# A change to a kernel

A Trainium2 kernel in raw Bass. Each change is traced through the code before it is run; then its result is given, and at the end why.

## The inputs

From the reference program:

~~~python
kernel_name = 'mk_cond_seq_d4_seqx_r8_6aba9f'
~~~

The reference program's inputs, by name, type and shape:

~~~text
x: float32 [2, 512, 128]
itok_B_0_15: int32 [2]
condB_theta: float32 [2]
condB_phi: float32 [2]
itok_B_34_63: int32 [2]
fside_Bx16xSxS_0: float32 [2, 16, 512, 512]
itok_B_6_14: int32 [2]
mask_Bx1xSxS_bk0: bool [2, 1, 512, 512]
L0_cond_down_W: float32 [32, 128]
L0_cond_down_b: float32 [32]
L0_cond_up_W: float32 [128, 32]
L0_cond_up_b: float32 [128]
L0_cond_expert_W: float32 [16, 32, 32]
L0_cond_expert_b: float32 [16, 32]
L0_cond_domain_emb: float32 [16, 32]
L0_cond_ln_gamma: float32 [128]
L0_cond_ln_beta: float32 [128]
L2_cond_W_ada: float32 [128, 256]
L2_cond_b_ada: float32 [256]
L2_cond_Wq: float32 [128, 128]
L2_cond_bq: float32 [128]
L2_cond_Wk: float32 [128, 128]
L2_cond_bk: float32 [128]
L2_cond_Wv: float32 [128, 128]
L2_cond_bv: float32 [128]
L2_cond_Wo: float32 [128, 128]
L2_cond_bo: float32 [128]
L2_cond_W1: float32 [128, 512]
L2_cond_b1: float32 [512]
L2_cond_W2: float32 [512, 128]
L2_cond_b2: float32 [128]
L2_cond_g2: float32 [128]
L2_cond_beta2: float32 [128]
L3_cond_ln_g: float32 [128]
L3_cond_ln_b: float32 [128]
L3_cond_subj_emb: float32 [32, 64]
L3_cond_hyp_w1: float32 [64, 128]
L3_cond_hyp_b1: float32 [128]
L3_cond_hyp_w2: float32 [128, 128]
L3_cond_hyp_b2: float32 [128]
L3_cond_sty_w1: float32 [128, 64]
L3_cond_sty_b1: float32 [64]
L3_cond_sty_w2: float32 [64, 256]
L3_cond_sty_b2: float32 [256]
L3_cond_router_w: float32 [128, 8]
L3_cond_exp_w1: float32 [8, 128, 512]
L3_cond_exp_b1: float32 [8, 512]
L3_cond_exp_w2: float32 [8, 512, 128]
L3_cond_exp_b2: float32 [8, 128]
~~~

## The kernel

This version passes the check below. Parts that the changes do not touch are left out, as marked.

~~~python
import math
from contextlib import ExitStack
import numpy as np
import concourse.bass as bass
from concourse import mybir
from concourse.alu_op_type import AluOpType as ALU
F32 = mybir.dt.float32
BF16 = mybir.dt.bfloat16
F32R = mybir.dt.float32r
I32 = mybir.dt.int32
U8 = mybir.dt.uint8
ACT = mybir.ActivationFunctionType
AX_X = mybir.AxisListType.X
P = 128
B, S, D = 2, 512, 128
TOK = B * S
NT = TOK // P
QT = S // P
A = 32
E0 = 16
NH, DH = 16, 8
HG = 4
NG = B * NH // HG
FF = 512
FT = FF // P
NE = 8
SUBJ, SE = 32, 64
VW = DH + 1
PARTS = 3
PRODUCTS = 8
UNITS = NG * QT
RING = 6
LAG = 5
LN_EPS = 1e-5
MASKED = -1e30
ROUND = 1.5 * 2.0 ** 23
TWO_PI = (6.28125, 0.00193500518798828125, 2 * math.pi - 6.28125 - 0.00193500518798828125)
PI_BELOW = 3.1415925
EARLY = (("ident", P), ("freq", 1), ("iota16", E0), ("row", 1), ("down", A))
LATE = (("w_ada", 2 * D), ("b_ada", 2), ("wq", D), ("wk", D), ("wv", D), ("wo", D), ("bq", 1), ("bk", 1),
        ("g2", 1), ("beta2", 1), ("ln_g", 1), ("ln_b", 1), ("router", NE), ("hyp_w2", D), ("hyp_b1", 1),
        ("hyp_b2", 1), ("sty_w1", D // 2), ("sty_b2", 2), ("b1", FT), ("exp_b1", NE * FT), ("w1", FF), ("w2", FF))
PACK32 = (("expert_w", E0 * A), ("expert_b", E0), ("emb", E0), ("down_b", 1), ("subj", SE), ("eye", A))
PACK64 = (("hyp_w1", D), ("sty_b1", 1), ("sty_w2", 2 * D))
ROWS = (("gamma", D), ("beta", D), ("bv", D), ("bo", D), ("b2", D))
(TURN_CTX0, TURN_CTX1, TURN_BACK, PROJECT, TURN_H, FF1_0, FF1_1, FF1_2, FF1_3, FF2, TURN_H3, ROUTE, TURN_GATES,
 GATED_BIAS) = STEPS = range(14)
FINISH_AT = (43, 45, 47, 49, 53, 56, 58, 60, 62, 64, 67, 69)
POOL_RESTS = (2, 3)
FINISH = {at: step for step, at in enumerate(FINISH_AT)}
def width(columns):
    return sum(n for _, n in columns)
def columns_of(tile, columns):
    out, at = {}, 0
    for name, n in columns:
        out[name] = tile[:, at:at + n]
        at += n
    return out
def build(nc, x_t, early_d, late_d, pack32_d, up_d, pack64_d, rows_d, ids_d, ang_d, bias_d, mask_d,
          w1_d, w2_d, eb2_d, out_d):
    with ExitStack() as ctx:
        def sb(name, shape, dt=F32):
            return ctx.enter_context(nc.sbuf_tensor(name, shape, dt))
        def sem(name):
            return ctx.enter_context(nc.semaphore(name))
        def sems(name, n=B):
            return [sem(f"{name}{i}") for i in range(n)]
        bank = [ctx.enter_context(nc.psum_tensor(f"bank{i}", [P, 512], F32)) for i in range(8)]
        score_ps, turned_ps, ctx_ps, aux_ps = bank[0:4], bank[4:6], bank[6], bank[7]
        q_dram = nc.dram_tensor("q_parts", (B, PRODUCTS, D, S), BF16).ap()
        k_dram = nc.dram_tensor("k_parts", (B, PRODUCTS, D, S), BF16).ap()
# ... lines 72 to 84 left out
        k_st = sb("k_st", [P, NH // HG, 2, S], BF16)
        v_all = sb("v_all", [P, NG, QT, HG, VW])
        v_st = sb("v_st", [P, 2, QT, HG, 32])
        mask = sb("mask", [P, NT, S], U8)
        mask_bf = sb("mask_bf", [P, QT, S], BF16)
        diag_masked = sb("diag_masked", [P, P], BF16)
        ctx_t = sb("ctx_t", [P, NH // HG, S])
        row_max = sb("row_max", [P, RING * HG])
        all_masked = sb("all_masked", [P, 3, NT])
        xt = sb("xt", [P, TOK])
        xn = sb("xn", [P, NT, D])
# ... lines 96 to 119 left out
        with ExitStack() as scope:
            def shared(name, shape, dt=F32):
                return scope.enter_context(nc.sbuf_tensor(name, shape, dt))
# ... lines 123 to 147 left out
        def rounded(ap):
            return ap.bitcast(F32R)
# ... lines 150 to 190 left out
        def wait(eng, semaphore, value):
            if value > 0:
                eng.wait_ge(semaphore, value)
        def chained(eng, semaphore):
            count = [0]
            def link(instruction):
                count[0] += 1
                instruction.then_inc(semaphore, 1)
                eng.wait_ge(semaphore, count[0])
            return link
        def half(b):
            return slice(QT * b, QT * b + QT)
        def tokens(b):
            return slice(S * b, S * b + S)
        def seeded_by_vector(unit, j):
            if j == 2:
                return unit % 2 == 1 if unit < UNITS // B else 2 * unit >= FINISH_AT[TURN_H]
            return j == 0
        def seeded_by_tensor(unit, j):
            return j == 3 and unit >= UNITS // B
# ... lines 211 to 220 left out
        def _(sp):
# ... lines 222 to 230 left out
            def load_bias(unit):
                group, tile, slot = unit // QT, unit % QT, unit % RING
                sp.dma_start(ring[:, slot, :, :],
                             bias_d[group, :, tile * P:(tile + 1) * P, :].rearrange("h p k -> p h k")
                             ).then_inc(bias_in[slot], 16)
            def write_parts(b):
                for level, arrived in enumerate((part_hi, part_mid, part_lo)):
                    for kind, dram in enumerate((q_dram, k_dram)):
                        sp.wait_ge(arrived, 2 * b + kind + 1)
                        rows_of = (range(PARTS * level, min(PARTS * level + PARTS, PRODUCTS)) if kind == 0
                                   else range(level, PRODUCTS, PARTS))
                        dest = dram[b, rows_of.start:rows_of.stop:rows_of.step]
                        source = parts[b][:, kind, level:level + 1, :].to_broadcast([P, len(rows_of), S])
                        sp.dma_start(dest.rearrange("r d s -> d r s"), source).then_inc(stacks_out[b], 16)
            def load_stack(group):
                b, g = group // (NH // HG), group % (NH // HG)
                for stack, dram in ((q_st, q_dram), (k_st, k_dram)):
                    source = dram[b].rearrange("r (g h c t) s -> g h r c (t s)", g=NH // HG, h=2, c=DH)
                    for h in range(2):
                        sp.dma_start(stack[64 * h:64 * h + 64, g, :, :].rearrange("p t s -> p (t s)"),
                                     source[g, h]).then_inc(stack_in[g], 16)
# ... lines 252 to 262 left out
            for u in range(RING, UNITS):
# ... lines 264 to 266 left out
                if (u + RING) % QT == 0 and NH // HG <= group < NG:
                    sp.wait_ge(qk_done, HG * QT * (group - NH // HG + 1))
                    load_stack(group)
            sp.wait_ge(pv_done, QT * (NG - 1))
            for e in range(NE):
                sp.dma_start(w_e[:, e, 0, :], w1_d[e]).then_inc(experts_in[e], 16)
# ... lines 273 to 279 left out
        def _(pool):
# ... lines 281 to 287 left out
            link(pool.tensor_scalar(trig_k, trig_x, 1 / (2 * math.pi), ROUND, ALU.mult, ALU.add))
            link(pool.tensor_scalar(trig_k, trig_k, ROUND, 0.0, ALU.subtract, ALU.add))
            for part in TWO_PI:
                link(pool.tensor_scalar(trig[:, 0:6], trig_k, -part, 0.0, ALU.mult, ALU.add))
                link(pool.tensor_tensor(trig_x, trig_x, trig[:, 0:6], ALU.add))
            link(pool.tensor_scalar(trig_x, trig_x, PI_BELOW, -PI_BELOW, ALU.min, ALU.max))
            link(pool.tensor_scalar(trig_k, trig_x, 0.0, 2.0, ALU.max, ALU.mult))
            link(pool.tensor_tensor(trig_k, trig_x, trig_k, ALU.subtract))
            link(pool.tensor_scalar(trig_k, trig_k, math.pi / 2, 0.0, ALU.add, ALU.add))
            link(pool.tensor_copy(trig[0:SE, 0:2], trig_x[0:SE, 0:2]))
# ... lines 298 to 303 left out
            def quads(ap):
                return ap.rearrange("p (i q e) -> p i q e", q=2, e=2)
# ... lines 306 to 320 left out
            def inverse_root(b, n):
                pool.wait_ge(var_ready[b], n + 1)
                pool.tensor_tensor(rstd[:, half(b)], rstd[:, half(b)], minus_half[:, :], ALU.pow
                                   ).then_inc(rstd_ready[b], 1)
            def swap(b):
                pool.wait_ge(norm_ready[b], 1)
                z = zn[:, half(b), :].rearrange("p t (i e) -> p t i e", e=2)
                o = swapped[:, half(b), :].rearrange("p t (i e) -> p t i e", e=2)
                w = rot_b[:, b:b + 1, :].to_broadcast([P, QT, D]).rearrange("p t (i e) -> p t i e", e=2)
                for e in range(2):
                    last = pool.tensor_tensor(o[:, :, :, e], z[:, :, :, 1 - e], w[:, :, :, e], ALU.mult)
                last.then_inc(swap_done, 1)
# ... lines 333 to 338 left out
            pool.wait_ge(in_mask, 16)
            pool.tensor_scalar(diag_masked[:, :], ident, MASKED, 0.0, ALU.mult, ALU.add)
            pool.tensor_copy(mask_bf[:, :, :], mask[:, half(1), :]).then_inc(mask_bf_ready, 1)
            def shift(unit, j):
                slot, n = unit % RING, (unit % RING) * HG + j
                pool.wait_ge(sum_done, HG * unit + j + 1)
                pool.tensor_scalar(ring[:, slot, j, :], ring[:, slot, j, :], -1.0, row_max[:, n:n + 1],
                                   ALU.mult, ALU.add).then_inc(shift_done, 1)
            def finish(b, step):
                if step in (PROJECT, FF2):
                    inverse_root(b, 2 if step == PROJECT else 3)
                if step == TURN_H3:
                    pool.wait_ge(t_var[b], 1)
                    pool.tensor_tensor(t_coef[:, 0, b:b + 1], t_coef[:, 0, b:b + 1], minus_half[:, 0:1], ALU.pow
                                       ).then_inc(t_rstd[b], 1)
            for s in range(UNITS + LAG):
                for j in range(HG):
                    if s < UNITS:
                        shift(s, j)
                    if j % 2 and 2 * s + j // 2 - 1 in FINISH:
                        finish(0, FINISH[2 * s + j // 2 - 1])
            def rests(e):
                for layer in range(2):
                    pool.wait_ge(w_hi_ready, 2 * e + layer + 1)
                    pool.tensor_tensor(rounded(w_rest[:, e, layer, :]), w_e[:, e, layer, :], w_hi[:, e, layer, :],
                                       ALU.subtract).then_inc(w_ready, 1)
            rests(0)
            rests(1)
            for c in range(B * NE):
                for f in POOL_RESTS:
                    pool.wait_ge(hid_hi_ready, c * FT + f + 1)
                    pool.tensor_tensor(rounded(hid_rest[:, c % 2, f, :]), hid[:, c % 2, f, :],
                                       hid_hi[:, c % 2, f, :], ALU.subtract).then_inc(pool_hid_ready, 1)
                if c + 2 < NE:
                    rests(c + 2)
                for step in STEPS[2 * c:2 * c + 2]:
                    finish(1, step)
        @block.scalar
        def _(act):
            act.dma_start(ids_i[:, :], ids_d.partition_broadcast(P)).then_inc(in_ids, 16)
            act.dma_start(angles[:, :], ang_d.partition_broadcast(P)).then_inc(in_angles, 16)
            act.dma_start(pack32[:, :], pack32_d).then_inc(in_p32, 16)
            act.wait_ge(in_p32, 16)
            for b in range(B):
                act.wait_ge(down_done, b + 1)
                act.activation(ad_h[:, tokens(b)], bank[b][0:A, :], ACT.Gelu, bias=W32["down_b"]
                               ).then_inc(gelu_ready, 1)
            act.wait_ge(trig_ready, 1)
            act.activation(trig, trig, ACT.Sin).then_inc(sin_done, 1)
            act.wait_ge(sin_done, 1)
            act.activation(silu_e, trig[:, 0:2], ACT.Exp, scale=-1.0).then_inc(silu_exp_done, 1)
            def root(b, n):
                act.wait_ge(var_ready[b], n + 1)
                act.activation(rstd[:, half(b)], rstd[:, half(b)], ACT.Sqrt).then_inc(rstd_ready[b], 1)
# ... lines 393 to 406 left out
            def affine(b):
                act.wait_ge(turned[b], 1)
                act.wait_ge(ada_ready, 1)
                act.activation(xt[:, tokens(b)], bank[(0, 4)[b]][:, :], ACT.Identity, bias=ada[:, 2 + b:3 + b],
                               scale=ada[:, b:b + 1]).then_inc(affine_done[b], 1)
            def split(b, level, arrived, done):
                for kind in range(2):
                    act.wait_ge(arrived, 2 * b + kind + 1)
                    act.activation(parts[b][:, kind, level, :], qk_f[b][:, 2 * kind + level, :], ACT.Copy
                                   ).then_inc(done, 1)
# ... lines 417 to 429 left out
            def seed(unit, j):
                if unit == 0:
                    act.wait_ge(primed, 1)
                    act.wait_ge(in_mask, 16)
                else:
                    act.wait_ge(sum_done, HG * (unit - 1) + j + 1)
                act.activation(score_ps[j][:, :], mask[:, unit // (NG // B * QT) * QT + unit % QT, :], ACT.Copy,
                               scale=MASKED).then_inc(seeded[j], 1)
            def exp(unit, j):
                group, qt = unit // QT, unit % QT
                if qt == 0 and j == 0:
                    wait(act, pv_done, QT * (group - 1))
                if unit == QT and j == 0:
                    act.wait_ge(stacks_out[1], 16 * 2 * PARTS)
                act.wait_ge(tr_done, HG * unit + j + 1)
                act.activation(probs[:, group % 2, j, :, qt * P:(qt + 1) * P],
                               turned_ps[j % 2][:, :].rearrange("p (k q) -> p k q", k=QT),
                               ACT.Exp, scale=-1.0).then_inc(exp_done, 1)
            def copy_ctx(group):
                act.wait_ge(pv_done, QT * (group + 1))
                if group >= NG // B:
                    act.wait_ge(ctx_turned[0], 2)
                act.activation(ctx_t[:, group % (NG // B), :], ctx_ps[:, :], ACT.Copy).then_inc(ctx_copied, 1)
            def finish(b, step):
                if step == TURN_BACK:
                    act.wait_ge(ctx_back[b], 1)
                    wait(act, wo_done[0], b)
                    act.activation(ctx_nt[:, :], aux_ps[:, :], ACT.Copy).then_inc(ctx_back_copied[b], 1)
                if step in (TURN_H, TURN_H3):
                    scale, offset = (L["g2"], L["beta2"]) if step == TURN_H else (L["ln_g"], L["ln_b"])
                    act.wait_ge(turned[b], 2 if step == TURN_H else 3)
                    act.activation(h_t[:, :], aux_ps[:, :], ACT.Identity, bias=offset, scale=scale
                                   ).then_inc(affine_done[b], 1)
                if step in (FF1_0, FF1_1, FF1_2, FF1_3):
                    f = step - FF1_0
                    act.wait_ge(ff1_done[b], f + 1)
                    wait(act, ff_ready[b], f - 1)
                    act.activation(ff_g[:, f % 2, :], aux_ps[:, :], ACT.Tanh, bias=b1_tanh[:, f:f + 1], scale=0.851)
                    wait(act, ff2_done[0], b)
                    act.activation(ff_a[:, f, :], aux_ps[:, :], ACT.Identity, bias=b1_half[:, f:f + 1], scale=0.5
                                   ).then_inc(ff_half[b], 1)
                if step == ROUTE:
                    act.wait_ge(route_in[b], 1)
                    act.wait_ge(tr_done, HG * UNITS)
                    act.activation(rounded(h3_parts[:, b, 0, :]), h3_t[:, tokens(b)], ACT.Copy).then_inc(h3_hi[b], 1)
                    act.wait_ge(logit_max[b], 1)
                    act.activation(route[:, 1, half(b), :], route[:, 0, half(b), :], ACT.Exp).then_inc(logit_exp[b], 1)
                if step == TURN_GATES:
                    act.wait_ge(comb_t_ready[b], 1)
                    wait(act, gate_done, NE * b)
                    act.activation(rounded(gates[:, 0, :]), comb_t[:, tokens(b)], ACT.Copy).then_inc(gates_hi[b], 1)
            for j in range(HG):
                if not seeded_by_vector(0, j):
                    seed(0, j)
            for s in range(UNITS + LAG):
                if s % QT == 1 and s >= 2 * QT:
                    copy_ctx(s // QT - 2)
                for j in range(HG):
                    if 1 <= s <= UNITS:
                        exp(s - 1, j)
                    if s + 1 < UNITS and not seeded_by_vector(s + 1, j) and not seeded_by_tensor(s + 1, j):
                        seed(s + 1, j)
                    if j % 2 and 2 * s + j // 2 - 1 in FINISH:
                        finish(0, FINISH[2 * s + j // 2 - 1])
                if s % QT == 2 and s // QT < NG:
                    group = s // QT
                    wait(act, pv_done, QT * (group - 1))
                    act.wait_ge(v_ready, group // (NG // B) + 1)
                    act.wait_ge(v_pad, 1)
                    act.activation(v_st[:, group % 2, :, :, 0:VW].rearrange("p k h c -> p (k h) c"),
                                   v_all[:, group, :, :, :].rearrange("p k h c -> p (k h) c"),
                                   ACT.Copy).then_inc(v_staged, 1)
            copy_ctx(NG - 1)
            def high_parts(e):
                act.wait_ge(experts_in[e], 32)
                act.wait_ge(pv_done, QT * NG)
                for layer in range(2):
                    act.activation(rounded(w_hi[:, e, layer, :]), w_e[:, e, layer, :], ACT.Copy
                                   ).then_inc(w_hi_ready, 1)
            def copy_gate(c):
                act.wait_ge(gate_done, c + 1)
                wait(act, hid_gated, (c - 1) * FT)
                act.activation(gate[:, c % 2, :], bank[6][:, :], ACT.Copy).then_inc(gate_copied, 1)
            def hidden(c):
                for f in range(FT):
                    act.wait_ge(hid_gated, c * FT + f + 1)
                    if f in POOL_RESTS:
                        act.activation(hid[:, c % 2, f, :], hid[:, c % 2, f, :], ACT.Relu).then_inc(hid_relu, 1)
                        act.wait_ge(hid_relu, c * len(POOL_RESTS) + POOL_RESTS.index(f) + 1)
                    act.activation(rounded(hid_hi[:, c % 2, f, :]), hid[:, c % 2, f, :], ACT.Relu
                                   ).then_inc(hid_hi_ready, 1)
            def copy_y(b):
                act.wait_ge(down_e_done, NE * (b + 1))
                wait(act, y_turned[0], b)
                act.activation(y_t[:, :], bank[4 + b][:, :], ACT.Copy).then_inc(y_copied[b], 1)
            high_parts(0)
            high_parts(1)
            for step in STEPS[len(FINISH_AT):]:
                finish(0, step)
            copy_gate(0)
            for c in range(B * NE):
                if c + 2 < NE:
                    high_parts(c + 2)
                if c + 1 < B * NE:
                    copy_gate(c + 1)
                hidden(c)
                if c == NE:
                    copy_y(0)
                for step in STEPS[2 * c:2 * c + 2]:
                    finish(1, step)
            copy_y(1)
        @block.tensor
        def _(pe):
            def turn(b, dest):
                for t in range(QT):
                    last = pe.transpose(dest[:, t * P:(t + 1) * P], zn[:, QT * b + t, :], ident)
                last.then_inc(turned[b], 1)
            pe.wait_ge(in_early, 16)
# ... lines 548 to 619 left out
            def turn_scores(unit, j):
                pe.wait_ge(shift_done, HG * unit + j + 1)
                wait(pe, exp_done, HG * unit + j - 1)
                for k in range(QT):
                    last = pe.transpose(turned_ps[j % 2][:, k * P:(k + 1) * P],
                                        ring[:, unit % RING, j, k * P:(k + 1) * P], ident)
                last.then_inc(tr_done, 1)
            def values(group, k):
                if k == 0:
                    pe.wait_ge(exp_done, HG * QT * (group + 1))
                    pe.wait_ge(v_staged, group + 1)
                    wait(pe, ctx_copied, group)
                for j in range(HG):
                    last = pe.matmul(ctx_ps[32 * j:32 * j + 32, :], v_st[:, group % 2, k, j, :],
                                     probs[:, group % 2, j, k, :], start=(k == 0), stop=(k == QT - 1))
                last.then_inc(pv_done, 1)
            def finish(b, step):
                if step in (TURN_CTX0, TURN_CTX1):
                    part = step - TURN_CTX0
                    pe.wait_ge(ctx_copied, NG // B * (b + 1))
                    wait(pe, ctx_scaled[b], part)
                    wait(pe, base_added[0], b)
                    kept = ident.rearrange("p (h c) -> p h c", c=32)[:, :, 0:VW]
                    for t in range(2):
                        at = (2 * part + t) * P
                        for g in range(NH // HG):
                            to = (t * (NH // HG) + g) * HG * VW
                            last = pe.matmul(aux_ps[:, to:to + HG * VW].rearrange("p (h c) -> p h c", c=VW),
                                             ctx_t[:, g, at:at + P], kept, start=True, stop=True)
                    last.then_inc(ctx_turned[b], 1)
                if step == TURN_BACK:
                    pe.wait_ge(ctx_scaled[b], 2)
                    for t in range(QT):
                        last = pe.transpose(aux_ps[:, t * P:(t + 1) * P], ctx_n[:, t, :], ident)
                    last.then_inc(ctx_back[b], 1)
                if step == PROJECT:
                    pe.wait_ge(ctx_back_copied[b], 1)
                    for t in range(QT):
                        at, dest = (QT * b + t) * P, aux_ps[:, t * P:(t + 1) * P]
                        pe.matmul(dest, xt[:, at:at + P], ident, start=True, stop=False)
                        last = pe.matmul(dest, ctx_nt[:, t * P:(t + 1) * P], L["wo"], start=False, stop=True)
                    last.then_inc(wo_done[b], 1)
                if step in (TURN_H, TURN_H3):
                    pe.wait_ge(norm_ready[b], 3 if step == TURN_H else 4)
                    turn(b, aux_ps)
                if step in (FF1_0, FF1_1, FF1_2, FF1_3):
                    f = step - FF1_0
                    pe.wait_ge(affine_done[b], 2)
                    wait(pe, ff_half[b], f)
                    pe.matmul(aux_ps[:, :], L["w1"][:, f * P:(f + 1) * P], h_t[:, :], start=True, stop=True
                              ).then_inc(ff1_done[b], 1)
                if step == FF2:
                    pe.wait_ge(ff_ready[b], FT)
                    for t in range(QT):
                        for f in range(FT):
                            last = pe.matmul(aux_ps[:, t * P:(t + 1) * P], ff_a[:, f, t * P:(t + 1) * P],
                                             L["w2"][:, f * P:(f + 1) * P], start=(f == 0), stop=(f == FT - 1))
                    last.then_inc(ff2_done[b], 1)
                if step == ROUTE:
                    pe.wait_ge(route_in[b], 1)
                    for t in range(QT):
                        last = pe.matmul(aux_ps[:, t * NE:(t + 1) * NE], h3_t[:, (QT * b + t) * P:(QT * b + t + 1) * P],
                                         L["router"], start=True, stop=True)
                    last.then_inc(logits_done[b], 1)
                if step == TURN_GATES:
                    pe.wait_ge(comb_ready[b], 1)
                    for t in range(QT):
                        last = pe.transpose(aux_ps[0:NE, t * P:(t + 1) * P], route[:, 11, QT * b + t, :], ident)
                    last.then_inc(comb_turned[b], 1)
                if step == GATED_BIAS:
                    pe.wait_ge(comb_t_ready[b], 1)
                    pe.wait_ge(in_eb2, 16)
                    for t in range(QT):
                        last = pe.matmul(aux_ps[:, t * P:(t + 1) * P], comb_t[:, (QT * b + t) * P:(QT * b + t + 1) * P],
                                         eb2[:, :], start=True, stop=True)
                    last.then_inc(eb2_done[b], 1)
            pe.wait_ge(qk_float, 4)
            pe.wait_ge(v_ready, 2)
            for s in range(UNITS + LAG):
                for j in (0, 2):
                    if s < UNITS:
                        score(s, j)
                        score(s, j + 1)
                    if 1 <= s <= UNITS:
                        turn_scores(s - 1, j)
                        turn_scores(s - 1, j + 1)
                    if j == 2 and s >= LAG:
                        values((s - LAG) // QT, (s - LAG) % QT)
                    if 2 * s + j // 2 in FINISH:
                        finish(0, FINISH[2 * s + j // 2])
            def product(out, w, w_rest, x, x_rest, first, last):
                pe.matmul(out, rounded(w), rounded(x), start=first, stop=False)
                pe.matmul(out, rounded(w_rest), rounded(x), start=False, stop=False)
                return pe.matmul(out, rounded(w), rounded(x_rest), start=False, stop=last)
            def spread_gates(c):
                b, e = c // NE, c % NE
                pe.wait_ge(gates_ready[b], 1)
                pe.wait_ge(eight_ready, 1)
                wait(pe, gate_copied, c)
                row = rounded(eight[:, e:e + 1]).to_broadcast([NE, P])
                pe.matmul(bank[6][:, :], row, rounded(gates[:, 0, :]), start=True, stop=False)
                pe.matmul(bank[6][:, :], row, rounded(gates[:, 1, :]), start=False, stop=True).then_inc(gate_done, 1)
            def layer1(c):
                b, e = c // NE, c % NE
                pe.wait_ge(h3_ready[b], 1)
                pe.wait_ge(w_ready, 2 * e + 1)
                if c == 0:
                    pe.wait_ge(sum_done, HG * UNITS)
                for f in range(FT):
                    wait(pe, hid_gated, (c - 1) * FT + f + 1)
                    cols = slice(f * P, (f + 1) * P)
                    product(bank[f][:, :], w_hi[:, e, 0, cols], w_rest[:, e, 0, cols], h3_parts[:, b, 0, :],
                            h3_parts[:, b, 1, :], True, True).then_inc(up_e_done, 1)
            def layer2(c):
                b, e = c // NE, c % NE
                pe.wait_ge(w_ready, 2 * e + 2)
                for f in range(FT):
                    if f in POOL_RESTS:
                        pe.wait_ge(pool_hid_ready, c * len(POOL_RESTS) + POOL_RESTS.index(f) + 1)
                    else:
                        pe.wait_ge(hid_ready, c * (FT - len(POOL_RESTS)) + f + 1)
                    cols = slice(f * P, (f + 1) * P)
                    last = product(bank[4 + b][:, :], w_hi[:, e, 1, cols], w_rest[:, e, 1, cols], hid_hi[:, c % 2, f, :],
                                   hid_rest[:, c % 2, f, :], e == 0 and f == 0, e == NE - 1 and f == FT - 1)
                last.then_inc(down_e_done, 1)
            def turn_out(b):
                pe.wait_ge(y_copied[b], 1)
                for t in range(QT):
                    last = pe.transpose(bank[4 + b][:, t * P:(t + 1) * P], y_t[:, t * P:(t + 1) * P], ident)
                last.then_inc(y_turned[b], 1)
            layer1(0)
            finish(0, TURN_GATES)
            spread_gates(0)
            finish(0, GATED_BIAS)
            pe.wait_ge(exp_done, HG * UNITS)
            spread_gates(1)
            for c in range(B * NE):
                if c + 1 == NE:
                    spread_gates(NE)
                if c + 1 < B * NE:
                    layer1(c + 1)
                if c + 2 < B * NE and c + 2 != NE:
                    spread_gates(c + 2)
                if c == NE:
                    turn_out(0)
                for step in STEPS[2 * c:2 * c + 1]:
                    finish(1, step)
                layer2(c)
                for step in STEPS[2 * c + 1:2 * c + 2]:
                    finish(1, step)
            turn_out(1)
        @block.vector
        def _(dve):
# ... lines 773 to 777 left out
            dve.tensor_copy(trig_x[:, 2:6], angles[:, :]).then_inc(ids_ready, 1)
            link(dve.tensor_scalar(dom, id_f[:, 0:2], 0.0, float(E0 - 1), ALU.max, ALU.min))
            link(dve.tensor_tensor(valid, dom, id_f[:, 0:2], ALU.is_equal))
            dve.wait_ge(in_early, 16)
            dve.wait_ge(in_p32, 16)
            for b in range(B):
                link(dve.tensor_scalar(hot[:, b, :], C["iota16"][0:A, :], dom[0:A, b:b + 1], None, ALU.is_equal))
                link(dve.tensor_tensor(sel_prod[:, b, :, :],
                                       W32["expert_w"].rearrange("a (o e) -> a o e", e=E0),
                                       hot[:, b:b + 1, :].to_broadcast([A, A, E0]), ALU.mult))
                link(dve.tensor_reduce(sel_w[:, b, :], sel_prod[:, b, :, :], AX_X, ALU.add))
                link(dve.tensor_tensor(sel_w[:, b, :], sel_w[:, b, :], W32["eye"], ALU.subtract))
                dve.scalar_tensor_tensor(sel_w[:, b, :], sel_w[:, b, :], valid[0:A, b:b + 1], W32["eye"],
                                         ALU.mult, ALU.add).then_inc(sel_ready, 1)
                dve.tensor_tensor(hot_prod[:, 2 * b, :], W32["expert_b"], hot[:, b, :], ALU.mult)
                link(dve.tensor_tensor(hot_prod[:, 2 * b + 1, :], W32["emb"], hot[:, b, :], ALU.mult))
                link(dve.tensor_reduce(emb_b[:, 2 * b:2 * b + 2], hot_prod[:, 2 * b:2 * b + 2, :], AX_X, ALU.add))
                link(dve.scalar_tensor_tensor(emb_b[:, 2 * b:2 * b + 1], emb_b[:, 2 * b:2 * b + 1],
                                              valid[0:A, b:b + 1], emb_b[:, 2 * b + 1:2 * b + 2],
                                              ALU.mult, ALU.add))
            link(dve.tensor_scalar(wrap, id_f[:, 4:6], 0.0, float(SUBJ), ALU.is_lt, ALU.mult))
            link(dve.tensor_tensor(style_cmp, id_f[:, 4:6], wrap, ALU.add))
            link(dve.tensor_scalar(style_cmp, style_cmp, 0.0, float(SUBJ - 1), ALU.max, ALU.min))
            dve.tensor_scalar(style_hot, style_cmp, C["row"], None, ALU.is_equal).then_inc(hyp_in, 1)
            def expert_out(b):
                dve.wait_ge(expert_done, b + 1)
                dve.tensor_scalar(ad_e[0:A, tokens(b)], bank[2 + b][0:A, :], emb_b[:, 2 * b:2 * b + 1],
                                  None, ALU.add).then_inc(expert_ready, 1)
            def moments_of(b, source=xn[:, :, :], first=0):
                for t in range(QT * b, QT * b + QT):
                    last = dve.bn_stats(stats[:, t, :], source[:, t - QT * b + first, :])
                link(last)
                for t in range(QT * b, QT * b + QT):
                    last = dve.bn_aggr(moments[:, t, :], stats[:, t, :])
                link(last)
                dve.tensor_scalar(rstd[:, half(b)], moments[:, half(b), 1], LN_EPS, None, ALU.add
                                  ).then_inc(var_ready[b], 1)
            def normalise(b, n):
                dve.wait_ge(rstd_ready[b], n + 1)
                if n < 2:
                    link(dve.reciprocal(rstd[:, half(b)], rstd[:, half(b)]))
                for t in range(QT * b, QT * b + QT):
                    source = tiles_of(bank[4 + b])[:, t - QT * b, :] if n == 0 else xn[:, t, :]
                    last = dve.tensor_scalar(zn[:, t, :], source, moments[:, t, 0:1], rstd[:, t:t + 1],
                                             ALU.subtract, ALU.mult)
                last.then_inc(norm_ready[b], 1)
            def tiles_of(ps):
                return ps[:, :].rearrange("p (t d) -> p t d", t=QT)
            def adapter_out(b):
                dve.wait_ge(up_done, b + 1)
                moments_of(b, tiles_of(bank[4 + b]))
            def rotate(b):
                dve.wait_ge(norm_ready[b], 1)
                dve.wait_ge(rot_ready, b + 1)
                link(dve.tensor_tensor(xn[:, half(b), :], zn[:, half(b), :],
                                       rot_a[:, b:b + 1, :].to_broadcast([P, QT, D]), ALU.mult))
                link(dve.tensor_tensor(xn[:, half(b), :], xn[:, half(b), :],
                                       rot_c[:, b:b + 1, :].to_broadcast([P, QT, D]), ALU.add))
                dve.wait_ge(swap_done, b + 1)
                link(dve.tensor_tensor(xn[:, half(b), :], xn[:, half(b), :], swapped[:, half(b), :], ALU.add))
                moments_of(b, first=QT * b)
            def q_and_k(b):
                for kind, (bias, scale) in enumerate(((L["bq"], 1 / math.sqrt(DH)), (L["bk"], 1.0))):
                    dve.wait_ge(qk_proj, 2 * b + kind + 1)
                    dve.tensor_scalar(qk_f[b][:, 2 * kind, :], bank[((2, 3), (5, 6))[b][kind]][:, :], bias, scale,
                                      ALU.add, ALU.mult).then_inc(qk_float, 1)
            def split(b, level, arrived, done):
                for kind in range(2):
                    dve.wait_ge(arrived, 2 * b + kind + 1)
                    dest = parts[b][:, kind, 2, :] if level else qk_f[b][:, 2 * kind + 1, :]
                    dve.tensor_tensor(dest, qk_f[b][:, 2 * kind + level, :], parts[b][:, kind, level, :],
                                      ALU.subtract).then_inc(done, 1)
            def values_of(b):
                dve.wait_ge(v_pad, 2)
                dve.wait_ge(v_proj, b + 1)
                for k in range(QT):
                    last = dve.tensor_tensor(
                        v_all[:, (NH // HG) * b:(NH // HG) * (b + 1), k, :, 0:DH],
                        bank[(1, 7)[b]][:, k * P:(k + 1) * P].rearrange("p (g h c) -> p g h c", g=NH // HG, h=HG),
                        R["bv"].rearrange("p (g h c) -> p g h c", g=NH // HG, h=HG), ALU.add)
                last.then_inc(v_ready, 1)
# ... lines 859 to 888 left out
            def seed(unit, j):
                if unit == 0:
                    dve.wait_ge(primed, 1)
                    dve.wait_ge(in_mask, 16)
                else:
                    dve.wait_ge(sum_done, HG * (unit - 1) + j + 1)
                dve.tensor_scalar(score_ps[j][:, :], mask[:, unit // (NG // B * QT) * QT + unit % QT, :], MASKED, None,
                                  ALU.mult).then_inc(seeded[j], 1)
            def add_bias(unit, j):
                slot, n = unit % RING, (unit % RING) * HG + j
                if j == 0:
                    dve.wait_ge(bias_in[slot], 16 * (unit // RING + 1))
                dve.wait_ge(qk_done, HG * unit + j + 1)
                dve.tensor_tensor_reduce(ring[:, slot, j, :], score_ps[j][:, :], ring[:, slot, j, :], 1.0,
                                         -3.0e38, ALU.add, ALU.max, row_max[:, n:n + 1]).then_inc(sum_done, 1)
            def rt(b, i):
                return route[:, i, half(b), :]
            def tok(b, i):
                return token[:, i, half(b)]
            def per_token(ap):
                return ap.unsqueeze(2).to_broadcast([P, QT, NE])
            logits = aux_ps[:, 0:QT * NE].rearrange("p (t e) -> p t e", e=NE)
            def top_two(b):
# ... lines 912 to 917 left out
                for i in range(2):
                    top, first = tok(b, 2 + i), tok(b, 4 + i)
                    equal, key, hot_e = rt(b, 3 + 4 * i), rt(b, 4 + 4 * i), rt(b, 5 + 4 * i)
                    link(dve.tensor_reduce(top, left, AX_X, ALU.max))
                    link(dve.tensor_tensor(equal, left, per_token(top), ALU.is_equal))
                    link(dve.scalar_tensor_tensor(key, equal, 100.0, order, ALU.mult, ALU.subtract))
                    link(dve.tensor_reduce(first, key, AX_X, ALU.max))
                    link(dve.tensor_tensor(hot_e, key, per_token(first), ALU.is_equal))
                    if i == 0:
# ... lines 927 to 932 left out
                dve.tensor_tensor(rt(b, 11), rt(b, 10), per_token(tok(b, 6)), ALU.mult).then_inc(comb_ready[b], 1)
            def finish(b, step):
                residual = xn[:, half(b), :]
                if step in (TURN_CTX0, TURN_CTX1):
                    part = step - TURN_CTX0
                    dve.wait_ge(ctx_turned[b], part + 1)
                    t0 = 2 * part
                    context = aux_ps[:, 0:2 * NH * VW].rearrange("p (h c) -> p h c", c=VW)
                    r = ctx_r[:, :, :].rearrange("p t h -> p (t h)")
                    link(dve.reciprocal(r, context[:, :, DH]))
                    link(dve.tensor_tensor(ctx_r[:, :, :], ctx_r[:, :, :],
                                           all_masked[:, 2, QT * b + t0:QT * b + t0 + 2].unsqueeze(2)
                                           .to_broadcast([P, 2, NH]), ALU.add))
                    link(dve.tensor_tensor(ctx_n[:, t0:t0 + 2, :].rearrange("p t (h c) -> p (t h) c", c=DH),
                                           context[:, :, 0:DH], r.unsqueeze(2).to_broadcast([P, 2 * NH, DH]),
                                           ALU.mult))
                    dve.tensor_copy(small[:, 54:55], ctx_r[:, 0, 0:1]).then_inc(ctx_scaled[b], 1)
                if step == PROJECT:
                    dve.wait_ge(wo_done[b], 1)
                    link(dve.tensor_tensor(residual, tiles_of(aux_ps), R["bo"].unsqueeze(1).to_broadcast([P, QT, D]),
                                           ALU.add))
                    moments_of(b, first=QT * b)
                if step == FF2:
                    dve.wait_ge(ff2_done[b], 1)
                    link(dve.tensor_tensor(residual, tiles_of(aux_ps), residual, ALU.add))
                    moments_of(b, first=QT * b)
                if step == ROUTE:
                    dve.wait_ge(logits_done[b], 1)
                    link(dve.tensor_reduce(tok(b, 0), logits, AX_X, ALU.max))
                    dve.tensor_tensor(rt(b, 0), logits, per_token(tok(b, 0)), ALU.subtract).then_inc(logit_max[b], 1)
                if step == TURN_GATES:
                    dve.wait_ge(comb_turned[b], 1)
                    dve.tensor_copy(comb_t[:, tokens(b)], aux_ps[0:NE, :]).then_inc(comb_t_ready[b], 1)
                if step == GATED_BIAS:
                    dve.wait_ge(eb2_done[b], 1)
                    dve.tensor_tensor(residual, tiles_of(aux_ps), residual, ALU.add).then_inc(base_added[b], 1)
            def settle(b, step):
# ... lines 970 to 982 left out
                if step == TURN_H3:
                    dve.wait_ge(affine_done[b], 3)
                    link(dve.bn_stats(t_stats[:, b, :], h_t[:, :]))
                    link(dve.bn_aggr(t_mom[:, b, :], t_stats[:, b, :]))
                    dve.tensor_scalar(t_coef[:, 0, b:b + 1], t_mom[:, b, 1:2], 1e-8, None, ALU.add
                                      ).then_inc(t_var[b], 1)
                    dve.wait_ge(t_rstd[b], 1)
                    link(dve.tensor_tensor(t_coef[:, 1, b:b + 1], t_coef[:, 0, b:b + 1], gam[:, b:b + 1], ALU.mult))
                    link(dve.tensor_tensor(t_coef[:, 2, b:b + 1], t_coef[:, 1, b:b + 1], t_mom[:, b, 0:1], ALU.mult))
                    link(dve.tensor_tensor(t_coef[:, 3, b:b + 1], bet[:, b:b + 1], t_coef[:, 2, b:b + 1],
                                           ALU.subtract))
                    dve.tensor_scalar(h3_t[:, tokens(b)], h_t[:, :], t_coef[:, 1, b:b + 1], t_coef[:, 3, b:b + 1],
                                      ALU.mult, ALU.add).then_inc(route_in[b], 1)
                if step == ROUTE:
                    dve.wait_ge(h3_hi[b], 1)
                    dve.tensor_tensor(rounded(h3_parts[:, b, 1, :]), h3_t[:, tokens(b)], h3_parts[:, b, 0, :],
                                      ALU.subtract).then_inc(h3_ready[b], 1)
                    top_two(b)
                if step == TURN_GATES:
                    dve.wait_ge(gates_hi[b], 1)
                    dve.tensor_tensor(rounded(gates[:, 1, :]), comb_t[:, tokens(b)], gates[:, 0, :], ALU.subtract
                                      ).then_inc(gates_ready[b], 1)
            seed(0, 0)
            for s in range(UNITS + LAG):
                for j in range(HG):
                    if s < UNITS:
                        add_bias(s, j)
                        if j % 2 and s + 1 < UNITS and seeded_by_vector(s + 1, j - 1):
                            seed(s + 1, j - 1)
                    if j % 2 and 2 * s + j // 2 - 1 in FINISH:
                        finish(0, FINISH[2 * s + j // 2 - 1])
                    if j % 2 and 2 * s + j // 2 - 2 in FINISH:
                        settle(0, FINISH[2 * s + j // 2 - 2])
                if s == NT + 1:
                    dve.tensor_copy(rounded(eight[:, :]), ident[0:NE, 0:NE]).then_inc(eight_ready, 1)
                if s < NT:
                    link(dve.tensor_reduce(all_masked[:, 0, s:s + 1], mask[:, s, :], AX_X, ALU.min))
                if s == NT:
                    link(dve.tensor_scalar(all_masked[:, 1, :], all_masked[:, 0, :], -1.0, 1.0, ALU.mult, ALU.add))
                    link(dve.reciprocal(all_masked[:, 2, :], all_masked[:, 1, :]))
                    link(dve.tensor_scalar(all_masked[:, 2, :], all_masked[:, 2, :], 0.0, None, ALU.mult))
                    dve.wait_ge(softplus_done, 1)
                    link(dve.tensor_scalar(gam, gam, 0.0, 1e-8, ALU.max, ALU.add))
                    link(dve.tensor_tensor(gam, gam, soft_l, ALU.add))
            for step in STEPS[len(FINISH_AT):]:
                finish(0, step)
                settle(0, step)
            def gated(c, f):
                dve.wait_ge(up_e_done, c * FT + f + 1)
                if f == 0:
                    dve.wait_ge(gate_copied, c + 1)
                    wait(dve, down_e_done, c - 1)
                dve.scalar_tensor_tensor(hid[:, c % 2, f, :], bank[f][:, :],
                                         L["exp_b1"][:, (c % NE) * FT + f:(c % NE) * FT + f + 1],
                                         gate[:, c % 2, :], ALU.add, ALU.mult).then_inc(hid_gated, 1)
            def rest(c, f):
                dve.wait_ge(hid_hi_ready, c * FT + f + 1)
                dve.scalar_tensor_tensor(rounded(hid_rest[:, c % 2, f, :]), hid[:, c % 2, f, :], 0.0,
                                         hid_hi[:, c % 2, f, :], ALU.max, ALU.subtract).then_inc(hid_ready, 1)
            def add_y(b):
                dve.wait_ge(base_added[b], 1)
                dve.wait_ge(y_turned[b], 1)
                dve.tensor_tensor(xn[:, half(b), :], tiles_of(bank[4 + b]), xn[:, half(b), :], ALU.add
                                  ).then_inc(y_added[b], 1)
            for f in range(FT):
                gated(0, f)
            for c in range(B * NE):
# ... lines 1050 to 1054 left out
                for step in STEPS[2 * c:2 * c + 1]:
                    finish(1, step)
                    settle(1, step)
                if c + 1 < B * NE:
                    for f in range(FT):
                        gated(c + 1, f)
                for step in STEPS[2 * c + 1:2 * c + 2]:
                    finish(1, step)
                    settle(1, step)
            add_y(1)
def kernel(**inputs):
    import concourse.bacc as bacc
    from concourse.bass_utils import run_bass_kernel_spmd
    def arr(name):
        return np.ascontiguousarray(np.asarray(inputs[name]))
    def l0(name):
        return arr("L0_cond_" + name)
    def l2(name):
        return arr("L2_cond_" + name)
    def l3(name):
        return arr("L3_cond_" + name)
    def pack(columns, parts):
        out = [parts[name].reshape(parts[name].shape[0], -1) for name, _ in columns]
        assert [p.shape[1] for p in out] == [n for _, n in columns]
        return np.ascontiguousarray(np.concatenate(out, axis=1), dtype=np.float32)
# ... lines 1080 to 1083 left out
    early = pack(EARLY, {
        "ident": np.eye(P, dtype=f32), "freq": np.concatenate([freq, freq])[:, None],
        "iota16": np.tile(np.arange(E0, dtype=f32), (P, 1)), "row": np.arange(P, dtype=f32)[:, None],
        "down": l0("down_W").T})
    def stacked(columns):
        return columns.reshape(-1, NH // HG, 2, 2, DH).transpose(0, 1, 3, 4, 2).reshape(-1, D)
    late = pack(LATE, {
        "w_ada": l2("W_ada"), "b_ada": l2("b_ada").reshape(2, D).T, "wq": stacked(l2("Wq")), "wk": stacked(l2("Wk")),
        "wv": l2("Wv"), "wo": l2("Wo"), "bq": stacked(l2("bq")).T, "bk": stacked(l2("bk")).T,
        "g2": l2("g2")[:, None], "beta2": l2("beta2")[:, None], "ln_g": l3("ln_g")[:, None],
        "ln_b": l3("ln_b")[:, None], "router": l3("router_w"), "hyp_w2": l3("hyp_w2"),
        "hyp_b1": l3("hyp_b1")[:, None], "hyp_b2": l3("hyp_b2")[:, None], "sty_w1": l3("sty_w1"),
        "sty_b2": l3("sty_b2").reshape(2, D).T, "b1": l2("b1").reshape(FT, P).T,
        "exp_b1": l3("exp_b1").reshape(NE * FT, P).T, "w1": l2("W1"),
        "w2": l2("W2").reshape(FT, P, D).transpose(1, 0, 2)})
    pack32 = pack(PACK32, {
        "expert_w": l0("expert_W").transpose(2, 1, 0), "expert_b": l0("expert_b").T,
        "emb": l0("domain_emb").T, "down_b": l0("down_b")[:, None], "subj": l3("subj_emb"),
        "eye": np.eye(A, dtype=f32)})
    pack64 = pack(PACK64, {"hyp_w1": l3("hyp_w1"), "sty_b1": l3("sty_b1")[:, None], "sty_w2": l3("sty_w2")})
    rows = np.concatenate([l0("ln_gamma"), l0("ln_beta"), l2("bv"), l2("bo"), l2("b2")])
    arrays = {
        "x_t": np.ascontiguousarray(x.T), "early": early, "late": late, "pack32": pack32,
        "up": np.concatenate([l0("up_W").T, l0("up_b")[None, :]]), "pack64": pack64, "rows": rows,
        "ids": np.concatenate([arr("itok_B_0_15"), arr("itok_B_34_63"), arr("itok_B_6_14")]),
        "ang": np.concatenate([arr("condB_theta"), arr("condB_phi")]),
# ... lines 1110 to 1114 left out
    args = [nc.dram_tensor(f"in_{n}", a.shape, mybir.dt.from_np(a.dtype), kind="ExternalInput").ap()
            for n, a in arrays.items()]
    args.append(nc.dram_tensor("out", (B, S, D), F32, kind="ExternalOutput").ap())
# ... lines 1118 to 1121 left out
~~~

## The check

Each version is built for the chip and then run in the instruction-level simulator with its race detector on. The run must end, and the outputs must be finite and agree with the reference within bounds. A version can fail by a data race, a semaphore race, a deadlock, NaN or inf, wrong values, a read of memory that it has not written, or a refusal by the build. The simulator fills memory that was never written with NaN and refuses most reads of bytes that still belong to an earlier tile. The race detector takes semaphore waits and drains, with what follows from them, as order. Queue order serves between TensorE's matmuls and transposes, except in the row-tile case below; on another engine it does not order a compute instruction's write after an earlier compute instruction's read, whatever the distance. It also counts as data races, when nothing orders them, two engines on one PSUM bank and 32-partition quadrant, reads included; two matmuls from different row tiles of one tiling mode into one bank and quadrant; and two Pool instructions in which different Q7 cores both read or both write the same 16 partitions, the cores being counted from each operand's start partition. A wait on an engine's compute instruction covers its earlier compute instructions. Most reads of SBUF or PSUM bytes last written under another tensor's name are refused, padding included.

## Change 1, to the kernel above

~~~diff
--- before.py
+++ after.py
@@ -8,7 +8,7 @@
 BF16 = mybir.dt.bfloat16
 F32R = mybir.dt.float32r
 I32 = mybir.dt.int32
-U8 = mybir.dt.uint8
+U8, U16 = mybir.dt.uint8, mybir.dt.uint16
 ACT = mybir.ActivationFunctionType
 AX_X = mybir.AxisListType.X
 P = 128
@@ -45,7 +45,8 @@
 ROWS = (("gamma", D), ("beta", D), ("bv", D), ("bo", D), ("b2", D))
 (TURN_CTX0, TURN_CTX1, TURN_BACK, PROJECT, TURN_H, FF1_0, FF1_1, FF1_2, FF1_3, FF2, TURN_H3, ROUTE, TURN_GATES,
  GATED_BIAS) = STEPS = range(14)
-FINISH_AT = (43, 45, 47, 49, 53, 56, 58, 60, 62, 64, 67, 69)
+FINISH_AT = (43, 45, 47, 49, 53, 56, 58, 60, 62, 64, 68, 73)
+AHEAD = 4
 POOL_RESTS = (2, 3)
 FINISH = {at: step for step, at in enumerate(FINISH_AT)}
 def width(columns):
@@ -362,15 +363,15 @@
                     pool.wait_ge(w_hi_ready, 2 * e + layer + 1)
                     pool.tensor_tensor(rounded(w_rest[:, e, layer, :]), w_e[:, e, layer, :], w_hi[:, e, layer, :],
                                        ALU.subtract).then_inc(w_ready, 1)
-            rests(0)
-            rests(1)
+            for e in range(AHEAD):
+                rests(e)
             for c in range(B * NE):
                 for f in POOL_RESTS:
                     pool.wait_ge(hid_hi_ready, c * FT + f + 1)
                     pool.tensor_tensor(rounded(hid_rest[:, c % 2, f, :]), hid[:, c % 2, f, :],
                                        hid_hi[:, c % 2, f, :], ALU.subtract).then_inc(pool_hid_ready, 1)
-                if c + 2 < NE:
-                    rests(c + 2)
+                if c + AHEAD < NE:
+                    rests(c + AHEAD)
                 for step in STEPS[2 * c:2 * c + 2]:
                     finish(1, step)
         @block.scalar
@@ -522,14 +523,14 @@
                 act.wait_ge(down_e_done, NE * (b + 1))
                 wait(act, y_turned[0], b)
                 act.activation(y_t[:, :], bank[4 + b][:, :], ACT.Copy).then_inc(y_copied[b], 1)
-            high_parts(0)
-            high_parts(1)
+            for e in range(AHEAD):
+                high_parts(e)
             for step in STEPS[len(FINISH_AT):]:
                 finish(0, step)
             copy_gate(0)
             for c in range(B * NE):
-                if c + 2 < NE:
-                    high_parts(c + 2)
+                if c + AHEAD < NE:
+                    high_parts(c + AHEAD)
                 if c + 1 < B * NE:
                     copy_gate(c + 1)
                 hidden(c)
@@ -747,8 +748,8 @@
                 for t in range(QT):
                     last = pe.transpose(bank[4 + b][:, t * P:(t + 1) * P], y_t[:, t * P:(t + 1) * P], ident)
                 last.then_inc(y_turned[b], 1)
+            finish(0, TURN_GATES)
             layer1(0)
-            finish(0, TURN_GATES)
             spread_gates(0)
             finish(0, GATED_BIAS)
             pe.wait_ge(exp_done, HG * UNITS)
@@ -1016,9 +1017,9 @@
                 if s == NT + 1:
                     dve.tensor_copy(rounded(eight[:, :]), ident[0:NE, 0:NE]).then_inc(eight_ready, 1)
                 if s < NT:
-                    link(dve.tensor_reduce(all_masked[:, 0, s:s + 1], mask[:, s, :], AX_X, ALU.min))
+                    link(dve.tensor_reduce(all_masked[:, 0, s:s + 1], mask[:, s, :].bitcast(U16), AX_X, ALU.min))
                 if s == NT:
-                    link(dve.tensor_scalar(all_masked[:, 1, :], all_masked[:, 0, :], -1.0, 1.0, ALU.mult, ALU.add))
+                    link(dve.tensor_scalar(all_masked[:, 1, :], all_masked[:, 0, :], 257.0, None, ALU.subtract))
                     link(dve.reciprocal(all_masked[:, 2, :], all_masked[:, 1, :]))
                     link(dve.tensor_scalar(all_masked[:, 2, :], all_masked[:, 2, :], 0.0, None, ALU.mult))
                     dve.wait_ge(softplus_done, 1)
~~~

### Trace

1. The diff, in order.
 - `U16` added as a dtype name.
 - `FINISH_AT`: the last two entries go from 67, 69 to 68, 73 (slots of TURN_H3 and ROUTE for half 0). `AHEAD = 4` is new.
 - Pool: `rests(0..3)` up front, then `rests(c + 4)`. Touches `w_hi`, `w_e`, `w_rest`, `w_hi_ready`, `w_ready`.
 - Scalar: `high_parts(0..3)` up front, then `high_parts(c + 4)`. Touches `experts_in`, `w_hi`, `w_hi_ready`.
 - Tensor: `finish(0, TURN_GATES)` moves before `layer1(0)`. Touches `aux_ps` (bank 7), banks 0 to 3, `comb_ready`, `comb_turned`, `up_e_done`.
 - Vector: the `all_masked` reduction reads `mask` as uint16, and the next operation becomes a subtraction of 257.

2. `U16`: it is used only in the mask reduction. `mask[:, s, :]` has 512 bytes per partition, so the view has 256 elements, and row offsets are multiples of 512, so the start is element-aligned if the tile is. The operand is an SBUF input of a Vector instruction. With mask bytes 0 or 1, each pair is 0, 1, 256 or 257, and the minimum is 257 only when every byte is 1. All of these are exact below 2^24.

3. The following line: `tensor_scalar(all_masked[:, 1, :], all_masked[:, 0, :], 257.0, None, ALU.subtract)`. The old value was 1 - min, which is 0 for a fully masked row and 1 otherwise. The new value is 0 for a fully masked row, and -257, -256 or -1 otherwise. The reciprocal is finite for the others, and times 0.0 it gives -0.0, which changes nothing when added to `ctx_r`. A fully masked row gives the same 1/0 times 0 as before. The instructions keep their `link` waits, so the numbers and the order stand. This hunk closes.

4. `FINISH_AT`, first the constants. B = 2, NH = 16, HG = 4 give NG = 8; QT = 4, so UNITS = 32. With LAG = 5 the loops run `for s in range(37)`, s from 0 to 36. `LAG` is not in the diff. The tuple still has 12 entries, so index 10 is TURN_H3 and index 11 is ROUTE, and `STEPS[len(FINISH_AT):]` is TURN_GATES and GATED_BIAS only.

5. Question: does every engine still reach each slot? Tensor tests `2 * s + j // 2 in FINISH` with j in (0, 2), giving 2s and 2s + 1. First trip 0 and 1, last trip 72 and 73. Slot 68 is met at s = 34, j = 0, and slot 73 at s = 36, j = 2. So Tensor issues both steps.

6. Scalar, Pool and Vector test `j % 2 and 2 * s + j // 2 - 1 in FINISH`. For j = 1 the value is 2s - 1, for j = 3 it is 2s. First trip: -1 and 0. Middle trip s = 22: 43 (TURN_CTX0) and 44. Last trip s = 36: 71 and 72. Slot 68 is met at s = 34, j = 3. Slot 73 would need 2s - 1 = 73, that is s = 37, outside the range. So `finish(0, ROUTE)` is never called on these three engines.

7. Vector's `settle` uses `2 * s + j // 2 - 2`: j = 1 gives 2s - 2, j = 3 gives 2s - 1. At s = 36 these are 70 and 71. Slot 68 is met at s = 35, j = 1, so `settle(0, TURN_H3)` runs and increments `route_in[0]`. Slot 73 would need s = 37, so `settle(0, ROUTE)` is never called. In the old code slot 69 was reached by finish at s = 35, j = 1 and by settle at s = 35, j = 3, so the old constants fitted.

8. Does something after the loops issue the lost step? Scalar's tail is `copy_ctx(NG - 1)`, the high parts, then `for step in STEPS[len(FINISH_AT):]: finish(0, step)`. Vector's tail is the same slice with finish and settle. Both start at step 12, TURN_GATES. The calls with `finish(1, step)` use half 1. Pool's tail has half 1 only, and Pool's finish has no ROUTE case anyway. These loops are printed whole, so no call for half 0 and ROUTE remains on Scalar or Vector.

9. What is lost with those calls. On Scalar: `.then_inc(h3_hi[b], 1)` and `.then_inc(logit_exp[b], 1)`. On Vector: `.then_inc(logit_max[b], 1)`, `.then_inc(h3_ready[b], 1)` and `top_two(b)`, whose last line increments `comb_ready[b]`. Each is for b = 0. `top_two` and `settle` are partly left out, but the call of `top_two` stands under `if step == ROUTE` in printed code, and the semaphore is per half, so half 1 cannot serve.

10. Tensor: at s = 36 it issues ROUTE for half 0. `route_in[0]` arrives from step 7, so four matmuls write logits into bank 7 and `logits_done[0]` becomes 1. Then comes `finish(0, TURN_GATES)`, whose first line is `pe.wait_ge(comb_ready[b], 1)`. The value stays 0, and Tensor stops there. Under the old order it would stop slightly later, since `layer1(0)` waits on `h3_ready[0]`, also lost.

11. The others. Vector's tail calls `finish(0, TURN_GATES)`, which waits for `comb_turned[0]`, made by the transposes behind Tensor's wait. Scalar's tail calls `finish(0, TURN_GATES)`, which waits for `comb_t_ready[0]`, made by Vector behind that wait. Pool, after its four `rests`, waits for `hid_hi_ready` to reach 3, which Scalar gives only in `hidden(0)`. Nothing can move.

12. Remaining hunks, for an earlier fault. `high_parts(e)` waits `experts_in[e]` at 32 and `pv_done` at 32, and increments `w_hi_ready` in order 1 to 16. `rests(e)` waits `2e + layer + 1`, the same order, and both index by e rather than by a two-slot ring. Calls: e = 0..3, then c + 4 for c = 0..3, so each of the 8 experts once on each engine. Pool's early work waits only on Scalar's early work, so there is no cycle.

13. The moved `finish(0, TURN_GATES)`: it would write bank 7, partitions 0 to 7, after `comb_ready[0]`, which by its place after the softmax follows the read of the logits; `layer1(0)` uses banks 0 to 3. No conflict is visible, and its instructions are never reached.

14. TURN_H3 at slot 68: Tensor at s = 34 waits `norm_ready[0]` at 4, after FF2 at slot 64 (Vector finish at s = 32, j = 3; settle at s = 33, j = 1). Scalar takes it at s = 34, Vector settles at s = 35, where it waits `t_rstd[0]` from Pool at s = 34. No cycle here.

15. Weighing: the only certain fault is slot 73, which lies one past the last slot (72) the Scalar and Vector loops can test. `comb_ready[0]` is never incremented, on every schedule, and Tensor, Vector, Scalar and Pool then block. No race, bad value or illegal operand is found before that point. The forecast is a deadlock.

Verdict before the run: it deadlocks (chance of passing: 2 in 100).

### Result

The version deadlocked.

~~~text
DeadlockException: Deadlock detected!
simulate(): machine quiescent with 30 timeline(s) still parked — deadlock:
  core 0 I-1201: parked on SemWait { wait: SyncWait { sync_type: semaphore, id: 222, ant_name: Some("comb_t_ready0"), wait_mode: sem_ge_imm, wait_value: Some(1), wait_reg: None }, receive_overhead_ns: 8 }
  core 0 I-199: parked on SemWait { wait: SyncWait { sync_type: semaphore, id: 240, ant_name: Some("y_added0"), wait_mode: sem_ge_imm, wait_value: Some(1), wait_reg: None }, receive_overhead_ns: 0 }
  core 0 I-2867: parked on SemWait { wait: SyncWait { sync_type: semaphore, id: 218, ant_name: Some("comb_ready0"), wait_mode: sem_ge_imm, wait_value: Some(1), wait_reg: None }, receive_overhead_ns: 29 }
  core 0 I-4300: parked on SemWait { wait: SyncWait { sync_type: semaphore, id: 220, ant_name: Some("comb_turned0"), wait_mode: sem_ge_imm, wait_value: Some(1), wait_reg: None }, receive_overhead_ns: 7 }
[cut]
~~~

## Trying a fix

Steps 6 to 11 found this fault. I-2867 is Tensor's wait for `comb_ready0`, I-4300 Vector's for `comb_turned0`, I-1201 Scalar's for `comb_t_ready0`; the message is cut. A repair needs a ROUTE slot of at most 71, because `settle` ends one slot before `finish`.

~~~diff
--- before.py
+++ after.py
@@ -46,5 +46,5 @@
 (TURN_CTX0, TURN_CTX1, TURN_BACK, PROJECT, TURN_H, FF1_0, FF1_1, FF1_2, FF1_3, FF2, TURN_H3, ROUTE, TURN_GATES,
  GATED_BIAS) = STEPS = range(14)
-FINISH_AT = (43, 45, 47, 49, 53, 56, 58, 60, 62, 64, 68, 73)
+FINISH_AT = (43, 45, 47, 49, 53, 56, 58, 60, 62, 64, 68, 71)
 AHEAD = 4
 POOL_RESTS = (2, 3)
~~~

Slot 71 is met by Tensor at s = 35, j = 2, by Scalar and Vector finish at s = 36, j = 1, and by settle at s = 36, j = 3, after `settle(0, TURN_H3)` at s = 35, j = 1. So `comb_ready[0]` is incremented. The remaining risk is the earlier `high_parts` and `rests` for experts 2 and 3: left-out allocations could place those bytes over live tensors. Their waits on `pv_done` and the per-expert indexing make that unlikely. Chance of passing: 90 in 100.

The patched version passed the check.

The run confirms that slot 71 cures the deadlock; the patched version was not run on a chip. The patch adds no wait and gives up two slots of the delay from 69 to 73. "A repair needs a ROUTE slot of at most 71" is too strong: one more trip of the Scalar and Vector loops would also serve, with the `copy_ctx(NG - 1)` after Scalar's loop dropped. The forecast's "unlikely" overlap rests on left-out allocations.

## Why change 1 failed

The deciding rule comes from the code: a wait needs an issued increment, so a slot of half 0 must lie within the range of each engine that has work in that step. Before the change the largest slot was 69, two below where `settle` ends, which protected ROUTE. A chip would hang too, since the hang guide of the Trainium skill names unsatisfiable semaphore waits as a cause; not run.

The trace in hindsight. The forecast was right, and by the true cause. Steps 6 and 7 decided it, and steps 9 to 11 predicted the chain of waits. One remark in step 10 is false: under the old order Tensor would stop at the same point, not slightly later, because `layer1(0)` waits on `h3_ready[0]` before its first matmul. Step 8's "These loops are printed whole" fits the two tail slices but not Vector's `for c in range(B * NE)` loop, where lines 1050 to 1054 are left out. The conclusion holds all the same, because Vector reaches that loop only after its `finish(0, TURN_GATES)`, where it is already stopped. Step 13 leans on `comb_ready[0]` following the softmax "by its place", with part of `top_two` and `settle` left out. The patched version keeps the mask reduction, `AHEAD`, the moved TURN_GATES and slot 68, so for the simulator and the inputs it ran on the result settles the doubts closed in steps 2, 3, 12, 13 and 14, though no run tested these hunks alone.

To carry over. When a step's slot number in a hand-made schedule is raised, compute the last slot that each engine's loop can test, including the engines that run one or two slots behind, and check that every increment of that step is still issued.
